# A change to a kernel

A Trainium2 kernel in raw Bass. Each change is traced through the code before it is run; then its result is given, and at the end why.

## The inputs

From the reference program:

~~~python
kernel_name = 'mk_conv_preact_d4_conv_nchw32_f53d75'
~~~

The reference program's inputs, by name, type and shape:

~~~text
x: float32 [8, 32, 256, 256]
L0_conv_w1: float32 [32, 32, 3, 3]
L0_conv_b1: float32 [32]
L0_conv_g1: float32 [32]
L0_conv_beta1: float32 [32]
L0_conv_w2: float32 [32, 32, 3, 3]
L0_conv_b2: float32 [32]
L0_conv_g2: float32 [32]
L0_conv_beta2: float32 [32]
L1_conv_t_grid: float32 [1, 256]
L1_conv_x_grid: float32 [1, 256]
L1_conv_wp1r: float32 [32, 32, 4]
L1_conv_wp1i: float32 [32, 32, 4]
L1_conv_wp2r: float32 [32, 32, 4]
L1_conv_wp2i: float32 [32, 32, 4]
L1_conv_wrr: float32 [32, 32, 4, 4]
L1_conv_wri: float32 [32, 32, 4, 4]
L2_conv_pn_g: float32 [32]
L2_conv_pn_b: float32 [32]
L2_conv_k1_ln_g: float32 [16]
L2_conv_k1_ln_b: float32 [16]
L2_conv_k1_ws: float32 [16, 128]
L2_conv_k1_wb: float32 [16, 16]
L2_conv_k1_bb: float32 [16]
L2_conv_k2_ln_g: float32 [16]
L2_conv_k2_ln_b: float32 [16]
L2_conv_k2_ws: float32 [16, 128]
L2_conv_k2_wb: float32 [16, 16]
L2_conv_k2_bb: float32 [16]
L2_conv_k3_ln_g: float32 [32]
L2_conv_k3_ln_b: float32 [32]
L2_conv_k3_ws: float32 [32, 256]
L2_conv_k3_wb: float32 [32, 32]
L2_conv_k3_bb: float32 [32]
L2_conv_k4_ln_g: float32 [32]
L2_conv_k4_ln_b: float32 [32]
L2_conv_k4_ws: float32 [32, 256]
L2_conv_k4_wb: float32 [32, 32]
L2_conv_k4_bb: float32 [32]
~~~

## The kernel

This version passes the check below. Parts that the changes do not touch are left out, as marked.

~~~python
from contextlib import ExitStack
import numpy as np
import concourse.bass as bass
from concourse import mybir
F32 = mybir.dt.float32
F32R = mybir.dt.float32r
I32 = mybir.dt.int32
ALU = mybir.AluOpType
ACT = mybir.ActivationFunctionType
P = 128
QUAD = 32
IMAGES, CH, ROWS, COLS = 8, 32, 256, 256
# ... lines 13 to 54 left out
def wait_past(eng, sem, value):
    if not isinstance(value, int) or value > 0:
        eng.wait_ge(sem, value)
def wait_both(eng, sem_a, value_a, sem_b, value_b):
    value_a, value_b = (v if isinstance(v, int) else eng.to_reg(v) for v in (value_a, value_b))
    wait_past(eng, sem_a, value_a)
    wait_past(eng, sem_b, value_b)
# ... lines 62 to 94 left out
class Net:
# ... lines 96 to 98 left out
    def sb(self, ctx, name, shape, dt=F32):
        self.count += 1
        return ctx.enter_context(self.nc.sbuf_tensor(f"{name}_{self.count}", shape, dt))
    def ps(self, ctx, name, shape):
        self.count += 1
        return ctx.enter_context(self.nc.psum_tensor(f"{name}_{self.count}", shape, F32))
    def sem(self, ctx, name):
        self.count += 1
        if ctx not in self.sems:
            self.sems[ctx] = []
            ctx.callback(self.clear, ctx)
        self.sems[ctx].append(self.nc.alloc_semaphore(f"{name}_{self.count}"))
        return self.sems[ctx][-1]
# ... lines 112 to 116 left out
def load_constants(net, ctx, names):
# ... lines 118 to 121 left out
    with ExitStack() as local:
        staged = {n: net.sb(local, "staged", list(ins[n].shape)) for n in selections}
        loaded = net.sem(local, "loaded")
        block = local.enter_context(nc.Block())
        @block.sync
        def _(sp):
            for n in names:
                sp.dma_start(staged.get(n, own[n])[:], ins[n]).then_inc(loaded, 16)
        @block.vector
        def _(dve):
            dve.wait_ge(loaded, 16 * len(names))
# ... lines 133 to 135 left out
def norm_vectors(net, stats, average, eps, scale, bias, gamma=None, beta=None):
    nc = net.nc
    n = stats.shape[1]
    with ExitStack() as local:
# ... lines 140 to 146 left out
        loaded, own, gmean, sp_ready, gvar = (net.sem(local, k) for k in ("loaded", "own", "gmean", "spread", "gvar"))
        block = local.enter_context(nc.Block())
        @block.sync
        def _(sp):
            sp.dma_start(matrix[:], net.ins["c_" + average]).then_inc(loaded, 16)
        @block.tensor
        def _(pe):
            pe.wait_ge(loaded, 16)
# ... lines 155 to 180 left out
                v.tensor_scalar(scale, y[:], gamma, None, ALU.mult)
            v.drain()
            v.tensor_tensor(t[:], mean[:], scale, ALU.mult)
            v.drain()
            if beta is None:
                v.tensor_scalar(bias, t[:], -1.0, None, ALU.mult)
            else:
                v.tensor_scalar(bias, t[:], -1.0, beta, ALU.mult, ALU.add)
            v.drain()
def input_stats(net, x_rows, stats):
    nc = net.nc
    span = 2
    with ExitStack() as local:
        xt = net.sb(local, "xt", [P, HALVES, span * TILE])
        part = net.sb(local, "part", [P, HALVES, span * TILE // BANK * 6])
        loaded = [net.sem(local, f"loaded{h}") for h in range(HALVES)]
        used = [net.sem(local, f"used{h}") for h in range(HALVES)]
        block = local.enter_context(nc.Block())
        wide = x_rows.rearrange("p (t n) -> p t n", n=span * TILE)
        into = stats.rearrange("p h (t n) -> p h t n", n=span * TILE // BANK * 6)
        @block.sync
        def _(sp):
            def load(t):
                for h in range(HALVES):
                    wait_past(sp, used[h], t)
                    sp.dma_start(xt[:, h, :], wide[P * h:P * h + P, t, :]).then_inc(loaded[h], 16)
            pipeline(sp, BANDS // span, [(0, load)])
        @block.vector
        def _(dve):
            v = nc.vector
            def measure(t):
                for h in range(HALVES):
                    dve.wait_ge(loaded[h], 16 * t + 16)
                    for k in range(span * TILE // BANK):
                        last = v.bn_stats(part[:, h, 6 * k:6 * k + 6], xt[:, h, BANK * k:BANK * k + BANK])
                    last.then_inc(used[h], 1)
                    v.drain()
                    v.tensor_copy(into[:, h, t, :], part[:, h, :])
            pipeline(dve, BANDS // span, [(0, measure)])
def rsqrt_keeping(dve, y, q, t, a):
    dve.tensor_scalar(y.bitcast(I32), q.bitcast(I32), -0.5, 1597463007.0, ALU.mult, ALU.add)
    dve.drain()
    dve.tensor_tensor(t, y, y, ALU.mult)
    dve.drain()
    dve.tensor_tensor(t, t, q, ALU.mult)
    dve.drain()
    dve.tensor_scalar(a, t, RSQRT[4], RSQRT[3], ALU.mult, ALU.add)
    dve.drain()
    dve.tensor_tensor(a, a, t, ALU.mult)
    dve.drain()
    dve.scalar_tensor_tensor(a, a, RSQRT[2], t, ALU.add, ALU.mult)
    dve.drain()
    dve.scalar_tensor_tensor(a, a, RSQRT[1], t, ALU.add, ALU.mult)
    dve.drain()
    dve.scalar_tensor_tensor(y, a, RSQRT[0], y, ALU.add, ALU.mult)
    dve.drain()
def conv_layer(net, source, scale, bias, weights, conv_bias, target, stats, first):
    nc, c = net.nc, net.c
    HT = HALO * COLS
    CHUNKS2 = TILE // BANK
    SLOT = 8
    with ExitStack() as local:
        def sb(name, shape, dt=F32):
            return net.sb(local, name, shape, dt)
        xt = sb("xt", [P, HALVES, HALO, COLS])
        xn = sb("xn", [P, HALVES, HT])
        sq = sb("sq", [P, HALVES, HT])
        u = sb("u", [P, HALVES, HALO, PAD])
        uc = sb("uc", [P, HALVES, GROUP, BAND // 2, PAD])
        v_sb = sb("v", [P, 2, HALVES, TILE])
        sqv = sb("sqv", [P, HALVES, TILE])
        w_sb = sb("w", [P, 2, 3, CH])
        cb = sb("cb", [P, 1])
        edge = sb("edge", [P, BANDS])
        part = sb("part", [P, HALVES, CHUNKS2 * 6])
        q, rn, t_, a_ = (sb(k, [P, 2, COLS]) for k in ("q", "rn", "t", "a"))
        nc_, l1, l2, sl, pl, xx, spread_of_u, spread_of_out = (sb(k, [P, COLS]) for k in (
            "nclip", "l1", "l2", "sl", "pl", "xx", "factor_u", "factor_out"))
        pc = net.ps(local, "pc", [P, 2, BANK])[:, :, 0:COLS]
        spread = net.ps(local, "spread", [P, GROUP, BANK])
# ... lines 261 to 273 stand in the diff
            return not isinstance(r, int) or 0 <= r < BANDS
        def rounds(eng, round_):
            for n in range(4):
                round_(n, n % 2)
            with eng.Fori(2, BANDS // 2) as pair:
                for parity in range(2):
                    round_(pair * 2 + parity, parity)
            for n in range(BANDS, BANDS + 5):
                round_(n, n % 2)
        @block.sync
        def _(sp):
            sp.dma_start(w_sb[:], weights).then_inc(ready, 16)
            sp.dma_start(cb[:], conv_bias).then_inc(ready, 16)
            sp.dma_start(edge[:], net.ins["c_edge"]).then_inc(ready, 16)
            def load(r):
                for h in range(HALVES):
                    wait_both(sp, normed, 2 * (r - 1) + h + 1, squared, 2 * (r - 1) + h + 1)
                    if first:
                        rows = source[P * h:P * h + P, :].rearrange("p (r w) -> p r w", w=COLS)
                        bands = source[P * h:P * h + P, :].rearrange("p (t n) -> p t n", n=TILE)
                        main = bands[:, r, :]
                        above = rows[:, (r * BAND + ROWS - 1) % ROWS, :]
                        below = rows[:, (r * BAND + BAND) % ROWS, :]
                    else:
                        main = source[r, h]
                        above = source[(r + BANDS - 1) % BANDS, h, :, (BAND - 1) * COLS:]
                        below = source[(r + 1) % BANDS, h, :, 0:COLS]
                    sp.dma_start(xt[:, h, 1:BAND + 1, :].rearrange("p r w -> p (r w)"), main).then_inc(loaded[h], 16)
# ... lines 302 to 314 stand in the diff
                    load(n)
                if exists(n - 3):
                    store(n - 3, 1 - parity, 0)
                if exists(n - 1):
                    regroup(n - 1, 0)
                    regroup(n - 1, 1)
                if exists(n - 3):
                    store(n - 3, 1 - parity, 1)
            rounds(sp, round_)
            for parity in range(2):
                for h in range(HALVES):
                    sp.wait_ge(stored[parity][h], 16 * BANDS // 2)
        @block.scalar
        def _(act):
            a = nc.scalar
            act.wait_ge(ready, 48)
            def source_of(h):
                return xt[:, h].rearrange("p r w -> p (r w)"), *(vec[:, h:h + 1] if first else vec for vec in (scale, bias))
            def square(r, h):
                src, scale_h, bias_h = source_of(h)
                wait_past(act, summed_u, 2 * (r - 1) + h + 1)
                act.wait_ge(loaded[h], 48 * r + 48)
# ... lines 337 to 343 stand in the diff
                act.wait_ge(normsq, r + 1)
                a.activation(l1[:], nc_[:], ACT.Ln, bias=1.0, scale=1.0)
                a.activation(l2[:], nc_[:], ACT.Ln, bias=1.0, scale=-1.0).then_inc(logs, 1)
            def evacuate(r, parity, h, groups):
                if groups[0] == 0:
                    wait_past(act, stored[parity][h], 8 * (r - parity))
                    wait_past(act, measured[h], r - 1)
                    wait_past(act, summed_out, 2 * (r - 1) + h + 1)
                for k in groups:
                    p, o = k // 2, k % 2
                    act.wait_ge(conv_ready, (2 * r + h) * 4 + k + 1)
                    src = conv[:, k % 2, :].rearrange("p (i w) -> p i w", i=2)
                    rows = slice(4 * p + o, 4 * p + o + 3, 2)
                    v_rows, sq_rows = (tile_.rearrange("p (r w) -> p r w", w=COLS)[:, rows, :]
                                       for tile_ in (v_sb[:, parity, h, :], sqv[:, h, :]))
                    a.activation(v_rows, src, ACT.Identity, bias=cb[:, 0:1])
                    a.activation(sq_rows, src, ACT.Square, bias=cb[:, 0:1]).then_inc(evacuated, 1)
            def round_(n, parity):
                if exists(n - 2):
                    evacuate(n - 2, parity, 0, (0, 1))
                if first and exists(n - 1):
                    logarithms(n - 1)
                if exists(n - 2):
                    evacuate(n - 2, parity, 0, (2, 3))
                if exists(n):
                    square(n, 0)
                    square(n, 1)
                if exists(n - 2):
                    evacuate(n - 2, parity, 1, (0, 1))
                if exists(n):
                    normalize(n, 0)
                if exists(n - 2):
                    evacuate(n - 2, parity, 1, (2,))
                if exists(n):
                    normalize(n, 1)
                if exists(n - 2):
                    evacuate(n - 2, parity, 1, (3,))
            rounds(act, round_)
        @block.tensor
        def _(pe):
            m = nc.tensor
            pe.wait_ge(ready, 48)
            def sum_squares(r):
                wait_past(pe, read, r)
                for h in range(HALVES):
                    pe.wait_ge(squared, 2 * r + h + 1)
                    for k in range(HALO):
                        b = HALO * h + k
                        q4 = QUAD * (b % 4)
                        last = m.matmul(pc[q4:q4 + QUAD, 0, :], c["ones"][:, b // 4, :], sq[:, h, COLS * k:COLS * k + COLS],
                                        start=(b < 4), stop=(b >= HALVES * HALO - 4), tile_position=(0, q4))
                    last.then_inc(summed_u, 1)
            def sum_out(r, h):
                if h == 0:
                    wait_past(pe, read, r + 2)
                pe.wait_ge(evacuated, (2 * r + h + 1) * 4)
                for k in range(BAND):
                    b = BAND * h + k
                    q4 = QUAD * (b % 4)
                    last = m.matmul(pc[q4:q4 + QUAD, 1, :], c["ones"][:, b // 4, :], sqv[:, h, COLS * k:COLS * k + COLS],
                                    start=(b < 4), stop=(b >= HALVES * BAND - 4), tile_position=(0, q4))
                last.then_inc(summed_out, 1)
            def spread_blocks(blocks, factor):
                for b in blocks:
                    bank, rows = b % GROUP, slice(QUAD * (b % GROUP), QUAD * (b % GROUP) + QUAD)
                    at = COLS * (b % SLOT // GROUP)
                    last = m.matmul(spread[:, bank, at:at + COLS], c["sel"][rows, b, :].bitcast(F32), factor[rows, :],
                                    start=True, stop=True, tile_position=(QUAD * bank, 0))
                return last
            def fill_u(r, slot):
                if slot == 0:
                    pe.wait_ge(factors_u_ready, r + 1)
                    if not isinstance(r, int) or r >= 2:
                        pe.wait_ge(taken_out, 2 * (r - 2) + 1)
                    else:
                        wait_past(pe, taken_u, 3 * r)
                else:
                    pe.wait_ge(taken_u, 3 * r + slot)
                spread_blocks(range(SLOT * slot, min(SLOT * slot + SLOT, HALVES * HALO)), spread_of_u).then_inc(spread_u, 1)
            def fill_out(r, h):
                if h == 0:
                    pe.wait_ge(factors_out_ready, r + 1)
                    if not isinstance(r, int) or r > 0:
                        pe.wait_ge(taken_out, 2 * r)
                    else:
                        pe.wait_ge(taken_u, 6)
                elif not isinstance(r, int) or r + 2 < BANDS:
                    pe.wait_ge(taken_u, 3 * (r + 2) + 3)
                else:
                    pe.wait_ge(taken_out, 2 * r + 1)
                spread_blocks(range(SLOT * h, SLOT * h + SLOT), spread_of_out).then_inc(spread_out, 1)
            def convolve(r, h, groups):
                pe.wait_ge(uc_loaded[h], (r + 1) * 256)
                for k in groups:
                    p, o = k // 2, k % 2
                    wait_past(pe, evacuated, (2 * r + h) * 4 + k - 1)
# ... lines 440 to 444 left out
                    last.then_inc(conv_ready, 1)
# ... lines 446 to 457 left out
                    fill_u(n - 1, 1)
                if exists(n - 2):
                    convolve(n - 2, 1, (1,))
                if exists(n):
                    sum_squares(n)
                if exists(n - 1):
                    fill_u(n - 1, 2)
                if exists(n - 2):
                    convolve(n - 2, 1, (2,))
                    sum_out(n - 2, 0)
                if exists(n - 3):
                    fill_out(n - 3, 1)
                if exists(n - 2):
                    convolve(n - 2, 1, (3,))
                    sum_out(n - 2, 1)
            rounds(pe, round_)
        @block.vector
        def _(dve):
            v = nc.vector
            v.memset(u[:, :, :, 0:1], 0.0)
            v.memset(u[:, :, :, PAD - 1:PAD], 0.0)
            v.drain()
            dve.wait_ge(ready, 48)
            def roots(ru, ro):
                with_u, with_out = exists(ru), exists(ro)
                both = slice(0 if with_u else 1, 2 if with_out else 1)
                if with_u:
                    dve.wait_ge(summed_u, 2 * ru + 2)
                if with_out:
                    dve.wait_ge(summed_out, 2 * ro + 2)
                v.tensor_scalar(q[:, both], pc[:, both], EPS_NORM * EPS_NORM, None, ALU.max).then_inc(read, 1)
                v.drain()
                rsqrt_keeping(v, rn[:, both], q[:, both], t_[:, both], a_[:, both])
                if with_out:
                    wait_past(dve, spread_out, 2 * ro)
                    v.tensor_scalar(spread_of_out[:], rn[:, 1], ATANH_MAX, 1.0, ALU.mult, ALU.min).then_inc(factors_out_ready, 1)
                if with_u and first:
                    v.tensor_tensor(nc_[:], q[:, 0], rn[:, 0], ALU.mult)
                    v.drain()
                    v.tensor_scalar(nc_[:], nc_[:], CLIP, None, ALU.min).then_inc(normsq, 1)
                    v.tensor_scalar(xx[:], q[:, 0], 0.05, None, ALU.min)
                    v.drain()
                    v.tensor_scalar(pl[:], xx[:], 1.0 / 11, 1.0 / 9, ALU.mult, ALU.add)
                    v.drain()
                    v.tensor_tensor(pl[:], pl[:], xx[:], ALU.mult)
                    for k in (7, 5, 3):
                        v.drain()
                        v.scalar_tensor_tensor(pl[:], pl[:], 1.0 / k, xx[:], ALU.add, ALU.mult)
                elif with_u:
                    v.tensor_scalar(sl[:], rn[:, 0], ATANH_MAX, 1.0, ALU.mult, ALU.min)
                v.drain()
            def factors_u(r):
                if first:
                    dve.wait_ge(logs, r + 1)
                    v.tensor_tensor(sl[:], l1[:], l2[:], ALU.subtract)
                    v.drain()
                    v.scalar_tensor_tensor(sl[:], sl[:], 0.5, rn[:, 0], ALU.mult, ALU.mult)
                    v.drain()
                    v.scalar_tensor_tensor(pl[:], pl[:], 1.0, sl[:], ALU.add, ALU.subtract)
                    v.drain()
                    v.scalar_tensor_tensor(pl[:], q[:, 0], 0.04, pl[:], ALU.is_lt, ALU.mult)
                    v.drain()
                    v.tensor_tensor(sl[:], sl[:], pl[:], ALU.add)
                    v.drain()
                wait_past(dve, spread_u, 3 * r)
                v.tensor_scalar(spread_of_u[:], sl[:], edge[:, bass.ds(r, 1)], None, ALU.mult).then_inc(factors_u_ready, 1)
            def product_u(h, first_row, rows, banks, half):
                at = slice(COLS * first_row, COLS * (first_row + rows))
                if half is None:
                    inside = lambda tile_: tile_.rearrange("p (z k) w -> p z k w", z=2)
                    factor = spread[:].rearrange("p k (z w) -> p z k w", z=2)
                else:
                    inside = lambda tile_: tile_
                    factor = spread[:, banks, COLS * half:COLS * half + COLS]
                return v.tensor_tensor(inside(u[:, h, first_row:first_row + rows, 1:COLS + 1]),
                                       inside(xn[:, h, at].rearrange("p (r w) -> p r w", w=COLS)), factor, ALU.mult)
            def take_u(r, slot):
                dve.wait_ge(spread_u, 3 * r + slot + 1)
                if slot == 0:
                    wait_past(dve, uc_loaded[0], 256 * r)
# ... lines 538 to 557 stand in the diff
                    last.then_inc(measured[h], 1)
                    v.drain()
                    v.tensor_copy(stats[:, h, r, :], part[:, h, :])
            def round_(n, parity):
                u_at, out_at, old = n - 1, n - 3, n - 4
                if exists(u_at) or exists(out_at):
                    roots(u_at, out_at)
                if exists(out_at):
                    take_out(out_at, 1 - parity, 0)
                if exists(u_at):
                    factors_u(u_at)
                if exists(old):
                    measure(old, parity, 1, (0, 1))
                if exists(u_at):
                    take_u(u_at, 0)
                if exists(old):
                    measure(old, parity, 1, (2, 3))
                if exists(u_at):
                    take_u(u_at, 1)
                if exists(out_at):
                    measure(out_at, 1 - parity, 0, (0, 1))
                if exists(u_at):
                    take_u(u_at, 2)
                if exists(out_at):
                    measure(out_at, 1 - parity, 0, (2, 3))
                    take_out(out_at, 1 - parity, 1)
            rounds(dve, round_)
def residual_layer(net, x_rows, source, scale, bias, target, stats):
    nc, c = net.nc, net.c
    CHUNKS = TILE // BANK
    with ExitStack() as local:
        def sb(name, shape, dt=F32):
            return net.sb(local, name, shape, dt)
        xt, sqh, sqr, o_sb, x1 = (sb(k, [P, HALVES, TILE]) for k in ("xt", "sqh", "sqr", "o", "x1"))
        tt, r_sb = (sb(k, [P, 2, HALVES, TILE]) for k in ("tt", "r"))
        squares_of, y, t_ = (sb(k, [P, 2, P]) for k in ("squares_of", "y", "t"))
        root, m, n, th, part_of = (sb(k, [P, P]) for k in ("root", "m", "n", "th", "part_of"))
        part = sb("part", [P, HALVES, CHUNKS * 6])
        sums = net.ps(local, "sums", [P, 2, BANK])[:, :, 0:P]
        spread = net.ps(local, "spread", [P, CHUNKS, BANK])
        total = net.ps(local, "total", [P, 2, BANK])
        def sem(name):
            return net.sem(local, name)
        x_loaded, stored = ([sem(f"{k}{h}") for h in range(2)] for k in ("x_loaded", "stored"))
        loaded = [[sem(f"loaded{parity}{h}") for h in range(2)] for parity in range(2)]
        rectified, squared, summed, read, norms, tanhs, factors, spread_ready, o_ready, added, half_ready, x1_ready, measured = (
            sem(k) for k in ("rectified", "squared", "summed", "read", "norms", "tanhs", "factors", "spread_ready",
                             "o_ready", "added", "half_ready", "x1_ready", "measured"))
        block = local.enter_context(nc.Block())
        def quad(n):
            return slice(QUAD * n, QUAD * n + QUAD)
        def cols(n):
            return slice(BANK * n, BANK * n + BANK)
        ON_DVE, ON_PE = slice(0, 2 * BANK), slice(2 * BANK, TILE)
        def two_bands(eng, band, ahead=0):
            for r in range(-ahead, 2):
                band(r, r % 2)
            with eng.Fori(1, BANDS // 2 - 1) as pair:
                band(pair * 2, 0)
                band(pair * 2 + 1, 1)
            for r in range(BANDS - 2, BANDS):
                band(r, r % 2)
        def exists(r):
            return not isinstance(r, int) or 0 <= r < BANDS
        @block.sync
        def _(sp):
            def load(r, parity):
                for h in range(HALVES):
                    wait_past(sp, squared, 2 * (r - 2) + h + 1)
                    sp.dma_start(tt[:, parity, h, :], source[r, h]).then_inc(loaded[parity][h], 16)
            def load_x(r, _):
                for h in range(HALVES):
                    piece = x_rows[P * h:P * h + P, :].rearrange("p (t n) -> p t n", n=TILE)[:, r, :]
                    wait_both(sp, added, 2 * (r - 1) + h + 1, half_ready, 2 * (r - 1) + h + 1)
                    sp.dma_start(xt[:, h, :], piece).then_inc(x_loaded[h], 16)
            def store(r, _):
                for h in range(HALVES):
                    wait_both(sp, x1_ready, 2 * r + h + 1, half_ready, 2 * r + h + 1)
                    sp.dma_start(target[r, h], x1[:, h, :]).then_inc(stored[h], 16)
            pipeline_by_two(sp, BANDS, [(0, load), (2, store), (1, load_x)])
# ... lines 638 to 640 left out
        def _(act):
            a = nc.scalar
            def squares(r, parity, h):
                act.wait_ge(loaded[parity][h], 8 * (r - parity) + 16)
# ... lines 645 to 650 left out
                a.activation(sqr[:, h, :], rectified_t, ACT.Square).then_inc(squared, 1)
# ... lines 652 to 654 left out
            def evacuate(r, h):
                wait_past(act, stored[h], 16 * r)
                wait_past(act, measured, 2 * (r - 1) + h + 1)
# ... lines 658 to 671 left out
        def _(pe):
            mm = nc.tensor
            def sum_squares(r, h):
                if h == 0:
                    wait_past(pe, read, r)
                pe.wait_ge(squared, 2 * r + h + 1)
# ... lines 678 to 715 left out
        def _(dve):
# ... lines 717 to 747 left out
            def measure(r, h):
# ... lines 749 to 753 left out
                last.then_inc(measured, 1)
# ... lines 755 to 772 left out
def spread_table(net, vectors, table):
    nc = net.nc
    with ExitStack() as local:
        wide = net.sb(local, "wide", [P, HALVES, P])
        rows = net.ps(local, "rows", [P, HALVES, P])
        ready, done = net.sem(local, "wide_ready"), net.sem(local, "rows_ready")
# ... lines 779 to 790 left out
def pole_kernels(net, g1, g2):
    nc, ins = net.nc, net.ins
    N = CH * KP
    with ExitStack() as local:
# ... lines 795 to 800 left out
        consts, inverse, transformed, kept = (net.sem(local, k) for k in ("consts", "inverse", "transformed", "kept"))
        poles = [net.sem(local, f"poles{n}") for n in range(2)]
# ... lines 803 to 854 left out
        def _(act):
            a = nc.scalar
            for n in range(2):
                for k in range(CHUNKS):
                    act.wait_ge(transformed, n * CHUNKS + k + 1)
                    i = slice(PER * k, PER * k + PER)
# ... lines 861 to 868 left out
def residues(net, source, scale_table, bias_table, g1, g2, coef):
    nc, ins = net.nc, net.ins
    with ExitStack() as local:
# ... lines 872 to 880 left out
        consts, t_ready, t_kept, o_ready, weighted, added, sampled = (net.sem(local, k) for k in (
            "consts", "t_ready", "t_kept", "o_ready", "weighted", "added", "sampled"))
        cleared = net.sem(local, "cleared")
        loaded = [net.sem(local, f"loaded{j}") for j in range(2)]
# ... lines 885 to 887 left out
        def _(sp):
            sp.dma_start(res[:], ins["res"]).then_inc(consts, 16)
            sp.dma_start(mask[:], ins["c_mask"]).then_inc(consts, 16)
            def load(t):
                for j in range(2):
                    wait_past(sp, sampled, (2 * (t - 1) + j + 1))
                    for b in range(IMAGES):
                        src = source[:, b // GROUP, CH * (b % GROUP) + 2 * t + j, :]
                        src = src.rearrange("r (y z w) -> r y z w", z=2, w=COLS)[:, :, 0, :]
                        sp.dma_start(rows[:, j, b, :], src).then_inc(loaded[j], 16)
            pipeline(sp, PAIRS, [(0, load)])
        @block.vector
        def _(dve):
            v = nc.vector
            def sample(t, j):
                dve.wait_ge(loaded[j], 128 * t + 128)
# ... lines 904 to 987 left out
def evaluate_residues(net, source, coef, target, stats):
    nc, ins = net.nc, net.ins
    with ExitStack() as local:
# ... lines 991 to 999 left out
        consts, angles, sines, grown, waves, t_ready, t_kept, o_ready, summed, measured = (net.sem(local, k) for k in (
            "consts", "angles", "sines", "grown", "waves", "t_ready", "t_kept", "o_ready", "summed", "measured"))
        loaded = [net.sem(local, f"loaded{j}") for j in range(2)]
        stored = [net.sem(local, f"stored{j}") for j in range(2)]
# ... lines 1004 to 1009 left out
        def _(sp):
# ... lines 1011 to 1013 left out
            def load(t, j):
                wait_past(sp, summed, IMAGES * (2 * (t - 1) + j + 1))
                for a in range(IMAGES):
                    sp.dma_start(xin[:, j, a, :], rows_of(source, a, 2 * t + j)).then_inc(loaded[j], 16)
# ... lines 1018 to 1054 left out
        def _(dve):
# ... lines 1056 to 1085 left out
            def add(t, j, images):
                if images[0] == 0:
                    dve.wait_ge(loaded[j], 16 * IMAGES * (t + 1))
# ... lines 1089 to 1134 left out
def norm_vectors_by_image(net, stats, scale, bias):
# ... lines 1136 to 1138 left out
    with ExitStack() as local:
# ... lines 1140 to 1143 left out
        s_mean, s_gm, s_e, s_gv = (net.sem(local, k) for k in ("mean", "gmean", "spread", "gvar"))
# ... lines 1145 to 1210 left out
def prepare_kan(net, k, scale, bias):
    nc, ins = net.nc, net.ins
    with ExitStack() as local:
        shift = net.ps(local, "shift", [P, HALVES])
        scale_of, more_of = (net.sb(local, n, [P, GROUP, HALVES]) for n in ("scale_of_image", "one_more"))
        loaded, shifted = (net.sem(local, s) for s in ("loaded", "shifted"))
# ... lines 1217 to 1220 left out
        def _(sp):
            for n in names:
                sp.dma_start(k[n][:], ins[n]).then_inc(loaded, 16)
            for n in range(GROUP):
                for g in range(GROUP):
                    sp.dma_start(scale_of[QUAD * n:QUAD * n + QUAD, g, :], scale[QUAD * g:QUAD * g + QUAD, :]).then_inc(loaded, 16)
            sp.wait_ge(loaded, 16 * count)
        @block.tensor
        def _(pe):
            pe.wait_ge(loaded, 16 * count)
            nc.tensor.matmul(shift[:], k["c_center"][:, 0, :], bias, start=True, stop=True).then_inc(shifted, 1)
        @block.vector
        def _(dve):
            v = nc.vector
            vec = k["kan_vec"]
            dve.wait_ge(loaded, 16 * count)
            v.tensor_scalar(more_of[:], scale_of[:], 1.0, None, ALU.add)
            v.drain()
            for h in range(HALVES):
                for n in range(GROUP):
                    rows = slice(QUAD * n, QUAD * n + QUAD)
                    for g in range(GROUP):
                        own = slice(QUAD * g, QUAD * g + QUAD)
# ... lines 1244 to 1262 left out
NORMS = (PN,) + KANS
# ... lines 1264 to 1312 left out
def window_layer(net, k, source, bias, target, stats):
# ... lines 1314 to 1324 left out
    with ExitStack() as local:
# ... lines 1326 to 1338 left out
        def sem(name):
            return net.sem(local, name)
        def sem_of(name, kinds):
            return {kind: net.sem(local, f"{name}{kind}") for kind in kinds}
        centered, moved, squared, var_ready, var_taken, factors, spread_ready, scaled = (sem_of(n, NORMS) for n in (
            "centered", "moved", "squared", "var_ready", "var_taken", "factors", "spread_ready", "scaled"))
        (normed, args, exps, ratios, grown, used, copied_y, copied_u, summed, measured, x_loaded, r_loaded, stored) = (
            sem(n) for n in ("normed", "args", "exps", "ratios", "grown", "used", "copied_y", "copied_u", "summed",
                             "measured", "x_loaded", "r_loaded", "stored"))
        tanh_ready, u_ready = (sem_of(n, (PN, K4)) for n in ("tanh_ready", "u_ready"))
        evacuated = sem_of("evacuated", (K1, K2, K4))
# ... lines 1350 to 1361 left out
        def cols(n):
            return slice(BANK * n, BANK * n + BANK)
        def rows(g):
            return slice(QUAD * g, QUAD * g + QUAD)
        def after(t, first=1):
# ... lines 1367 to 1391 left out
        def _(sp):
# ... lines 1393 to 1400 left out
            def load_r(t, h):
                pieces = chunks_first(source[band(t, h), h])
                wait_both(sp, stored, 16 * t, measured, t)
                for n in range(CHUNKS):
                    sp.dma_start(R[rows(n), :].rearrange("c (g w) -> c g w", g=GROUP), pieces[n]).then_inc(r_loaded, 16)
            def store(t, h):
                tile_ = target[band(t, h), h]
                sp.wait_ge(evacuated[K4], t + 1)
                sp.dma_start(tile_, R[:]).then_inc(stored, 16)
            def feed_y(kind, t, h):
                wait_both(sp, normed if kind == K1 else copied_y, t + 1, exps, exps_done(kind, t - 1) if after(t) else 0)
# ... lines 1412 to 1421 left out
            def give_back(kind, t):
                if kind == K1:
                    wait_both(sp, used, BASES * slot_no(K3, t - 1) + (SILU_AT + 1) if after(t) else 0, evacuated[kind], t + 1)
                else:
                    wait_both(sp, summed, t, evacuated[kind], t + 1)
# ... lines 1427 to 1448 left out
        def _(act):
# ... lines 1450 to 1456 left out
            def square(kind, t, h):
# ... lines 1458 to 1461 left out
                a.activation(sq[:], norm_in(kind, h), ACT.Square).then_inc(squared[kind], 1)
            def tanh(kind, t, h):
                if kind == PN:
# ... lines 1465 to 1468 left out
                    act.wait_ge(normed, t + 1)
# ... lines 1470 to 1490 left out
            def evacuate(kind, t, h):
                act.wait_ge(used, BASES * slot_no(kind, t) + BASES)
                dst = R[:] if kind == K4 else silu_of(kind, h)
                a.activation(dst, out_flat, ACT.Identity, bias=out_b(kind, h)).then_inc(evacuated[kind], 1)
# ... lines 1495 to 1525 left out
        def _(dve):
# ... lines 1527 to 1531 left out
            def turn_y(t, h):
                dve.wait_ge(normed, t + 1)
# ... lines 1534 to 1557 left out
            def scale(kind, t, h):
# ... lines 1559 to 1563 left out
                if kind == PN:
                    dve.wait_ge(scaled[kind], t + 1)
                    v.tensor_scalar(Y[:, h], Y[:, h], vec[:, 1:2], None, ALU.add).then_inc(normed, 1)
# ... lines 1567 to 1577 left out
            def measure(t, h):
                dve.wait_ge(evacuated[K4], t + 1)
                for n in range(CHUNKS):
                    last = v.bn_stats(part[:, 6 * n:6 * n + 6], R[:, cols(n)])
                last.then_inc(measured, 1)
# ... lines 1583 to 1625 left out
        def _(pe):
# ... lines 1627 to 1644 left out
            def center(kind, t, h):
# ... lines 1646 to 1650 left out
                elif kind == K3:
                    pe.wait_ge(normed, t + 1)
# ... lines 1653 to 1665 left out
            def variance(kind, t, h):
                norm_banks_free("variance", kind, t)
                pe.wait_ge(squared[kind], t + 1)
# ... lines 1669 to 1683 left out
            def products(kind, n, t, h):
                if n == 0:
                    last = slot_no.before(kind, t)
                    if last is not None:
                        pe.wait_ge(summed if last[0] == K3 else evacuated[last[0]], last[1] + 1)
# ... lines 1689 to 1738 left out
def pattern_layer(net, source, scale, bias, out):
# ... lines 1740 to 1744 left out
    with ExitStack() as local:
# ... lines 1746 to 1752 left out
        prepared, diff_ready, tanh_ready, x_taken, acc_ready, out_ready = (
            net.sem(local, n) for n in ("prepared", "diff_ready", "tanh_ready", "x_taken", "acc_ready", "out_ready"))
        loaded = [[net.sem(local, f"loaded{parity}{h}") for h in range(HALVES)] for parity in range(2)]
        stored = [net.sem(local, f"stored{h}") for h in range(HALVES)]
        block = local.enter_context(nc.Block())
        bands = out.rearrange("b c r w -> (b c) (r w)").rearrange("p (t n) -> p t n", n=TILE)
        def quad(g):
            return slice(QUAD * g, QUAD * g + QUAD)
        def region(dr, dc):
            return slice(1 - dr, BAND + 1), slice(0 if dc > 0 else 1, PAD if dc < 0 else PAD - 1)
# ... lines 1763 to 1765 left out
        def _(sp):
            def load(r, parity):
                for h in range(HALVES):
                    pieces = ((slice(1, BAND + 1), source[r, h]), (slice(0, 1), source[(r + BANDS - 1) % BANDS, h, :, TILE - COLS:]),
                              (slice(HALO - 1, HALO), source[(r + 1) % BANDS, h, :, 0:COLS]))
                    wait_both(sp, x_taken, 2 * (r - 2) + h + 1, diff_ready, len(DIRS) * (2 * (r - 2) + h + 1))
                    for rows, src in pieces:
                        sp.dma_start(xt[:, parity, h, rows, 1:COLS + 1], src.rearrange("p (r w) -> p r w", w=COLS)).then_inc(
                            loaded[parity][h], 16)
# ... lines 1775 to 1785 left out
        def _(dve):
# ... lines 1787 to 1806 left out
            def differences(r, parity, h):
                i = 2 * r + h
                dve.wait_ge(loaded[parity][h], loads_done(r, parity))
# ... lines 1810 to 1858 left out
        def _(pe):
# ... lines 1860 to 1871 left out
            def sums(r, parity, h):
                pe.wait_ge(loaded[parity][h], loads_done(r, parity))
# ... lines 1874 to 1892 left out
            pe.wait_ge(loaded[0][0], tanhs_due)
# ... lines 1894 to 2019 left out
~~~

## The check

Each version is built for the chip and then run in the instruction-level simulator with its race detector on. The run must end, and the outputs must be finite and agree with the reference within bounds. A version can fail by a data race, a semaphore race, a deadlock, NaN or inf, wrong values, a read of memory that it has not written, or a refusal by the build. The simulator fills memory that was never written with NaN and refuses most reads of bytes that still belong to an earlier tile.

## Change 1, to the kernel above

~~~diff
--- before.py
+++ after.py
@@ -261,13 +261,12 @@
         conv = net.ps(local, "conv", [P, 2, BANK])
         def sem(name):
             return net.sem(local, name)
-        loaded, uc_loaded, u_done, out_done, measured = ([sem(f"{k}{h}") for h in range(2)] for k in (
-            "loaded", "uc_loaded", "u_done", "out_done", "measured"))
+        loaded, uc_loaded, measured = ([sem(f"{k}{h}") for h in range(2)] for k in ("loaded", "uc_loaded", "measured"))
         stored = [[sem(f"stored{parity}{h}") for h in range(2)] for parity in range(2)]
         ready = sem("params")
-        (normed, squared, summed_u, normsq, logs, factors_u_ready, spread_u, taken_u, conv_ready, evacuated, summed_out,
+        (normed, squared, summed_u, normsq, logs, factors_u_ready, spread_u, taken_u, u_done, conv_ready, evacuated, summed_out,
          factors_out_ready, spread_out, taken_out, read) = (sem(k) for k in (
-             "normed", "squared", "summed_u", "normsq", "logs", "factors_u", "spread_u", "taken_u", "conv_ready",
+             "normed", "squared", "summed_u", "normsq", "logs", "factors_u", "spread_u", "taken_u", "u_done", "conv_ready",
              "evacuated", "summed_out", "factors_out", "spread_out", "taken_out", "read"))
         block = local.enter_context(nc.Block())
         def exists(r):
@@ -302,13 +301,13 @@
                     sp.dma_start(xt[:, h, 0, :], above).then_inc(loaded[h], 16)
                     sp.dma_start(xt[:, h, BAND + 1, :], below).then_inc(loaded[h], 16)
             def regroup(r, h):
-                wait_both(sp, u_done[h], r + 1, conv_ready, (2 * (r - 1) + h + 1) * 4)
+                wait_both(sp, taken_u if h else u_done, 3 * r + 3 if h else r + 1, conv_ready, (2 * (r - 1) + h + 1) * 4)
                 for b in range(GROUP):
                     for k in range(4):
                         sp.dma_start(uc[QUAD * k:QUAD * k + QUAD, h, b, :, :],
                                      u[QUAD * b:QUAD * b + QUAD, h, k:k + BAND - 1:2, :]).then_inc(uc_loaded[h], 16)
             def store(r, parity, h):
-                sp.wait_ge(out_done[h], r + 1)
+                sp.wait_ge(taken_out, 2 * r + h + 1)
                 sp.dma_start(target[r, h], v_sb[:, parity, h, :]).then_inc(stored[parity][h], 16)
             def round_(n, parity):
                 if exists(n):
@@ -337,7 +336,7 @@
                 a.activation(sq[:, h, :], src, ACT.Square, bias=bias_h, scale=scale_h).then_inc(squared, 1)
             def normalize(r, h):
                 src, scale_h, bias_h = source_of(h)
-                wait_past(act, u_done[h], r)
+                wait_past(act, taken_u if h else u_done, 3 * r if h else r)
                 act.wait_ge(loaded[h], 48 * r + 48)
                 a.activation(xn[:, h, :], src, ACT.Identity if first else ACT.Relu, bias=bias_h, scale=scale_h).then_inc(normed, 1)
             def logarithms(r):
@@ -538,20 +537,19 @@
                     dve.wait_ge(normed, 2 * r + 1)
                     product_u(0, 0, 8, None, None).then_inc(taken_u, 1)
                 elif slot == 1:
-                    product_u(0, 8, 2, slice(0, 2), 0).then_inc(u_done[0], 1)
+                    product_u(0, 8, 2, slice(0, 2), 0).then_inc(u_done, 1)
                     wait_past(dve, uc_loaded[1], 256 * r)
                     dve.wait_ge(normed, 2 * r + 2)
                     product_u(1, 0, 2, slice(2, 4), 0)
                     product_u(1, 2, 4, slice(0, 4), 1).then_inc(taken_u, 1)
                 else:
                     product_u(1, 6, 4, slice(0, 4), 0).then_inc(taken_u, 1)
-                    v.drain().then_inc(u_done[1], 1)
             def take_out(r, parity, h):
                 dve.wait_ge(spread_out, 2 * r + h + 1)
                 rows = v_sb[:, parity, h, :].rearrange("p (z k w) -> p z k w", z=2, k=GROUP)
                 v.tensor_tensor(rows, rows, spread[:].rearrange("p k (z w) -> p z k w", z=2), ALU.mult).then_inc(taken_out, 1)
-                v.drain().then_inc(out_done[h], 1)
             def measure(r, parity, h, chunks):
+                dve.wait_ge(taken_out, 2 * r + h + 1)
                 for k in chunks:
                     last = v.bn_stats(part[:, h, 6 * k:6 * k + 6], v_sb[:, parity, h, BANK * k:BANK * k + BANK])
                 if chunks[-1] == CHUNKS2 - 1:
~~~

### Trace

Step 1. The hunks.
- Hunk 1: `u_done` becomes one semaphore, `out_done` disappears, and `u_done` joins the scalar tuple.
- Hunk 2: `regroup` waits `u_done >= r+1` for h=0 and `taken_u >= 3r+3` for h=1. `store` waits `taken_out >= 2r+h+1`. These guard `u` and `v_sb`.
- Hunk 3: `normalize` waits `u_done >= r` for h=0 and `taken_u >= 3r` for h=1. This guards `xn`.
- Hunk 4: slot 1 increments `u_done`. The drains with increments at the end of `take_u` slot 2 and of `take_out` go. `measure` gains `dve.wait_ge(taken_out, 2 * r + h + 1)`.

Step 2. Do the tuple names match? The targets run `spread_u, taken_u, u_done, conv_ready`, and the strings run `"spread_u", "taken_u", "u_done", "conv_ready"`. The three per-half lists have three strings. No printed line still says `u_done[h]` or `out_done`. PE lines 440 to 444 and 446 to 457 are left out, so a use there cannot be checked.

Step 3. Counts on `taken_u`. Each band increments it three times: slot 0 at `product_u(0, 0, 8, None, None)`, slot 1 at `product_u(1, 2, 4, ...)`, slot 2 at `product_u(1, 6, 4, ...)`. Band 0 ends at 3, band 1 at 6, band 10 at 33, so 3r+3 is the end of band r. Could 3r+3 be met by another increment? Every one comes from VectorE in program order, so the count 3r+3 can only be slot 2 of band r.

Step 4. Does `taken_u >= 3r+3` cover every write of `u[:, 1]`? The writes are rows 0-1 (no increment), rows 2-5 (increment to 3r+2), and rows 6-9 (increment to 3r+3). Slot 2 begins with `dve.wait_ge(spread_u, 3 * r + slot + 1)`. PE's `fill_u(r, 2)` raises that after `pe.wait_ge(taken_u, 3 * r + slot)`, which is 3r+2, so rows 2-5 are complete before slot 2 starts. The open question is rows 0-1, whose instruction increments nothing and is followed at once by the one for rows 2-5. The Trainium skill's page on PSUM states that the VectorE queue is strict FIFO, and its VectorE page says the next operation does not start until the 8-stage pipe empties, though one that is not held starts earlier. That page warns that this is no visibility fence for a same-engine reader issued with no semaphore. Here the reader is a DMA behind a semaphore raised by a later instruction, and another semaphore round trip through PE plus slot 2 itself lie between rows 0-1 and that increment. The rows 0-1 write is therefore well behind when 3r+3 appears.

Step 5. The same for h=0: `u_done` is raised by rows 8-9, after the slot 1 wait `spread_u >= 3r+2`. That count follows `fill_u(r, 1)`, which waited `taken_u >= 3r+1`. Rows 0-7 are thus complete before rows 8-9 start. One increment per band gives r+1 at band r. The pad columns come from the memsets before the first loop, which keep their drain.

Step 6. `normalize(r, 1)` overwrites `xn[:, 1]`, read by the three h=1 products of band r-1. Their last increment makes 3(r-1)+3 = 3r. At r=0 `wait_past` skips, at r=1 it waits 3, at a register r it passes an expression. `normalize(r, 0)` waits r on `u_done`, whose r-th increment is the last h=0 read of band r-1. Both hold.

Step 7. `store`. `take_out(r, parity, h)` writes `v_sb` with one instruction that raises `taken_out` itself. Order is h=0 then h=1 in each round: band 0 gives 1 and 2, band 1 gives 3 and 4, so 2r+h+1 is exact. The increment is on the writing instruction, which the skill's PSUM page says fires on completion. Nothing from the removed drain is needed by the DMA.

Step 8. `measure` on VectorE reads `v_sb` just rewritten on the same engine, the case the removed drain had covered. The new wait stands before the loop of `bn_stats`, in each call. For round n=3: `take_out(0, 1, 0)` raises 1, later `measure(0, 1, 0, (0, 1))` waits 1. At the round's end `take_out(0, 1, 1)` raises 2, and in round 4 `measure(0, 0, 1, (0, 1))` waits 2. A middle round has `measure(n-4, parity, 1, ...)` waiting 2(n-4)+2, raised at the end of round n-1. The final round, n = BANDS+3, waits 2·BANDS, raised in round BANDS+2. Every wait names an increment issued earlier on the same queue, so it cannot block itself.

Step 9. What else leaned on the removed drains? After `take_out(..., 0)` comes `factors_u`, which reads `l1`, `l2`, `rn`, `q`, `pl` and `sl`. `roots` ends with `v.drain()`, and no later VectorE instruction writes them before that point; `l1` and `l2` come from ScalarE, behind `dve.wait_ge(logs, r + 1)`. `take_out` itself touches only `v_sb` and `spread`. After slot 2 comes `measure` on `v_sb` and `part`, or the next `roots`, where `q` is written first and `v.drain()` follows before `rn` or `sl` is rewritten. The readers of `q` in `factors_u` are already drained there.

`part[:, h]`: its reader `tensor_copy` is followed by drains in the next `roots`. In the last rounds, where `roots` is absent, the h=1 copy of round BANDS+2 is followed by the drain in `measure(out_at, ..., 0, (2, 3))` before round BANDS+3 writes `part[:, 1]`.

Step 10. Overwrites by other agents. ACT's `evacuate` of band r waits for `stored`, `measured >= r-1` and `summed_out`, all untouched; `measured` is still raised by the last `bn_stats`, after the new wait. PSUM `spread` is rewritten by PE after `taken_u` or `taken_out`, which are raised by the same reading instructions as before.

Step 11. Deadlock and operands. `regroup(r, 1)` waits for the product that used to precede the drain, so no wait moved later in the cycle. The count `3 * r + 3 if h else r + 1` is an int in prologue and tail and an expression in the loop, where `wait_both` takes it through `eng.to_reg`. The new VectorE and SP counts have the form already given to `wait_ge` elsewhere. A few more register values per round arise; the register budget is not printed.

Step 12. Weighing. No fault was found. The riskiest new access is the regroup DMA's read of `u[:, 1]` rows 0-1 without a drain. It is closed by `dve.wait_ge(spread_u, 3 * r + slot + 1)` together with in-order execution ahead of the slot 2 increment. `measure` is closed by its new wait. The forecast is a pass, with leftover doubt about the hidden PE lines and the register count.

Verdict before the run: it passes the check (chance of passing: 88 in 100).

### Result

The version passed the check.

## Why change 1 passed

A near version failed with a data race:

~~~text
RaceCondition: Single-core race (core 0)
READ(v_34) without proper synchronization with prior op WRITE(v_34) which is DVE instruction #1637, but this READ is only synchronized with DVE instructions through #1635.
Prior Instruction I-2985 : DVE TensorTensor wait:S[spread_out_79]>=64 out=[dt.float32@v_34_set+6144:[[8192, 128], [1, 2048]]] in=[dt.float32@v_34_set+6144:[[8192, 128], [1, 2048]], dt.float32@spread_53_set:[[2048, 128], [256, 2], [512, 4], [1, 256]]] op=AluOpType.mult  update:S[taken_out_80]++1
Current Instruction I-2986 : DVE BNStats out=[dt.float32@part_39_set+24:[[48, 128], [1, 6]]] in=[dt.float32@v_34_set+6144:[[8192, 128], [1, 512]]] 
~~~

From that version to this one:

~~~diff
--- before.py
+++ after.py
@@ -550,4 +550,5 @@
                 v.tensor_tensor(rows, rows, spread[:].rearrange("p k (z w) -> p z k w", z=2), ALU.mult).then_inc(taken_out, 1)
             def measure(r, parity, h, chunks):
+                dve.wait_ge(taken_out, 2 * r + h + 1)
                 for k in chunks:
                     last = v.bn_stats(part[:, h, 6 * k:6 * k + 6], v_sb[:, parity, h, BANK * k:BANK * k + BANK])
~~~

The most fragile place is the same-engine read-after-write on `v_sb`. `take_out` rewrites it, and `measure` reads it with `bn_stats`. The change removed the drain at the end of `take_out`, so for band 31, h=1, where no other drain lies between them, only `dve.wait_ge(taken_out, 2 * r + h + 1)` orders the pair. The multiply raises `taken_out` itself.

The near version lacks that one line. Its message names the pair: a TensorTensor with `wait:S[spread_out_79]>=64`, so 2r+h+1 = 64, r = 31, h = 1, and the adjacent BNStats into `part_39_set+24`. That is `take_out` of band 31 at the end of round 34, followed in round 35 by `measure(old, parity, 1, (0, 1))`. There `u_at` is 34 and `out_at` is 32, so `roots`, whose drains separate the pair in earlier rounds, does not run. In the kernel before change 1 `v.drain().then_inc(out_done[h], 1)` stood between them.

The deciding rule is on the VectorE skill page: queue order and the pipeline drain do not make a same-engine read-after-write safe. The message agrees, calling the read synchronised only through #1635, with the write at #1637. Whether the near version would read stale bytes on a chip is not run.

The trace in hindsight. The forecast was right. Step 8 decided it: it saw that the removed drain had covered `measure` and that each new wait names an increment already issued on the same queue. Its 2·BANDS for the last read is 64, the count to which the write in the message brings `taken_out` one round earlier; the 64 printed in the message is that write's own wait on `spread_out`.

Two slips. Step 8's calls for round 3 carry the wrong parity: `parity` is 1 there and the code passes `1 - parity`, so they are `take_out(0, 0, 0)`, `measure(0, 0, 0, (0, 1))` and `take_out(0, 0, 1)`; the counts do not depend on it. Step 8's "The final round, n = BANDS+3" is also false. `range(BANDS, BANDS+5)` ends at BANDS+4; BANDS+3 is only the last round that calls `measure`.

Step 12 ranked the `regroup` read as riskiest; the near run fails at `measure` instead. The counts 3r+3, 3r and r+1 in steps 3 to 6 recount correctly. The pass settles the doubts left open in steps 2 and 11, the unseen PE lines and the register count, for the build and simulator.

To carry over. When a drain after a Vector write is removed, find the next Vector reader of those bytes, including in the tail rounds where the instructions between them vanish, and check that another drain or a wait covers the write, such as a wait on an increment carried by the write itself.
